# A change to a kernel

A Trainium2 kernel in raw Bass. Each change is traced through the code before it is run; then its result is given, and at the end why.

## The inputs

From the reference program:

~~~python
kernel_name = 'mk_gnn_ffn_d2_gnn_r32_28da9c'
~~~

The reference program's inputs, by name, type and shape:

~~~text
x: float32 [256, 512]
src: int32 [4352]
dst: int32 [4352]
edge_attr_128: float32 [4352, 128]
L0_gnn_W: float32 [512, 512]
L0_gnn_b: float32 [512]
L0_gnn_diffusion_weights: float32 [4]
L0_ffn_gw1: float32 [512, 256]
L0_ffn_gb1: float32 [256]
L0_ffn_gw2: float32 [256, 8]
L0_ffn_gb2: float32 [8]
L0_ffn_we1: float32 [8, 512, 1024]
L0_ffn_be1: float32 [8, 1024]
L0_ffn_we2: float32 [8, 1024, 512]
L0_ffn_be2: float32 [8, 512]
L1_gnn_W1: float32 [512, 640]
L1_gnn_b1: float32 [512]
L1_gnn_W2: float32 [512, 512]
L1_gnn_b2: float32 [512]
L1_gnn_W_ih: float32 [1536, 512]
L1_gnn_W_hh: float32 [1536, 512]
L1_gnn_b_ih: float32 [1536]
L1_gnn_b_hh: float32 [1536]
L1_gnn_gamma: float32 [512]
L1_gnn_beta: float32 [512]
L1_gnn_run_mean: float32 [512]
L1_gnn_run_var: float32 [512]
L1_ffn_router_w: float32 [512, 8]
L1_ffn_router_b: float32 [8]
L1_ffn_Wi: float32 [8, 512, 2048]
L1_ffn_Wh: float32 [8, 512, 2048]
L1_ffn_b: float32 [8, 2048]
L1_ffn_Wo: float32 [8, 512, 512]
L1_ffn_bo: float32 [8, 512]
~~~

## The kernel

This version passes the check below. Parts that the changes do not touch are left out, as marked.

~~~python
import numpy as np
import concourse.bass as bass
from concourse import mybir
from contextlib import ExitStack
P = 128
T = 256
NT = T // P
D = 512
KB = D // P
E = 8
MORE = 2 * T // (P + 1)
EDGES = 4352
ET = EDGES // P
C = 512
EPS = 1e-5
RAW = 4
SPL = 4
HOT0 = 16
GRP = 4
NG = -(-ET // GRP)
HOT1 = 5
GATH = 5
SUMS = 2
MSG = 3
EAHEAD = 3
EBANKS = 4
FFN_IN, FFN_OUT = 2, 2
LSTM_IN, LSTM_OUT = 3, 1
def moe_order(layer, n_in, n_out):
    order = []
    for step in range(E + 1):
        if step < E:
            order += [(layer, "in", step, c) for c in range(n_in)]
        if step >= 1:
            order += [(layer, "out", step - 1, c) for c in range(n_out)]
    return order
FFN_ORDER = moe_order("ffn", FFN_IN, FFN_OUT)
LSTM_ORDER = moe_order("lstm", LSTM_IN, LSTM_OUT)
EC = FFN_IN + FFN_OUT
GNN_ORDER = [("gnn", "W1")] + [("gnn", "Whh", g) for g in range(3)] + [("gnn", "W2")] \
    + [("gnn", "Wih", g) for g in range(3)]
ORDER = [("L0", "W")] + FFN_ORDER + GNN_ORDER + LSTM_ORDER
CHUNK = {key: n for n, key in enumerate(ORDER)}
def moe_store(layer, n_in):
    return [(layer, "in", e, c) if c < n_in else (layer, "out", e, c - n_in)
            for e in range(E) for c in range(EC)]
STORE = [("L0", "W")] + moe_store("ffn", FFN_IN) + GNN_ORDER + moe_store("lstm", LSTM_IN)
PLACE = {key: n for n, key in enumerate(STORE)}
def build(nc, A, out, node_rows):
    f32, f32r, bf16, i32, u32 = (mybir.dt.float32, mybir.dt.float32r, mybir.dt.bfloat16,
                                 mybir.dt.int32, mybir.dt.uint32)
    ALU = mybir.AluOpType
    ACT = mybir.ActivationFunctionType
    AX = mybir.AxisListType.X
    ctx = ExitStack()
    with ctx:
        def sb(name, shape, dt=f32, stack=ctx):
            return stack.enter_context(nc.sbuf_tensor(name, shape, dt))
        def sem(name):
            return ctx.enter_context(nc.semaphore(name))
# ... lines 61 to 79 left out
        iota_b = sb("iota_b", [P, T], bf16)
        more_i = [sb(f"more_i{i}", [P, 1 + MORE], i32) for i in range(2)]
        rw = sb("rw", [P, KB, E])
        gb = sb("gb", [P, 2, E])
        with ExitStack() as st:
            g0_src_f = sb("g0_src_f", [P, ET], f32, st)
            g0_S = sb("g0_S", [P, HOT0, T], bf16, st)
# ... lines 87 to 101 left out
        with ExitStack() as st:
# ... lines 103 to 111 left out
            G = sb("G", [P, 2, NT, P], f32r, st)
            GT = sb("GT", [P, 3, T], f32r, st)
# ... lines 114 to 137 left out
            rank = sb("rank", [P, E], f32, st)
            picked = sb("picked", [P, MORE, E], f32, st)
            prod = sb("prod", [P, 2 * NT, E], f32, st)
            ids = sb("ids", [P, 1 + MORE], f32, st)
            more_pc = sb("more_pc", [P, MORE, 2 * NT], f32, st)
            sel_m = sb("sel_m", [2 * E, 2, P], f32, st)
            sel_more = sb("sel_more", [2 * E, MORE, P], f32r, st)
            b_raw = sb("b_raw", [2 * E, 3 * C], f32, st)
            b_out = sb("b_out", [E, D], f32, st)
            gw1 = sb("gw1", [P, KB, 256], f32, st)
            gb1 = sb("gb1", [P, 2], f32, st)
            gw2 = sb("gw2", [P, 2, E], f32, st)
        with ExitStack() as st:
            g1_xT_hi = sb("g1_xT_hi", [P, NT, KB, P], f32r, st)
            g1_xT_lo = sb("g1_xT_lo", [P, NT, KB, P], f32r, st)
# ... lines 153 to 159 left out
            galpha = sb("galpha", [4, 1], f32, st)
            with ExitStack() as st2:
                ea = sb("ea", [P, 3, GRP * P], f32, st2)
                ea_hi = sb("ea_hi", [P, 2, GRP * P], f32r, st2)
# ... lines 164 to 167 left out
                m_lo = sb("m_lo", [P, MSG, D], f32r, st2)
            with ExitStack() as st2:
                pad = sb("pad0", [P, 7, GRP * P], f32, st2)
                gb_raw = sb("gb_raw", [4, 3 * D], f32, st2)
                g1_it = sb("g1_it", [4, 3, P], f32, st2)
                g1_t = sb("g1_t", [4, 3, P], f32, st2)
            with ExitStack() as st2:
                S1 = sb("S1", [P, NT, D], f32, st2)
                agg = sb("agg", [P, NT, D], f32, st2)
# ... lines 177 to 187 left out
        B = [ctx.enter_context(nc.psum_tensor(f"bank{i}", [P, C], f32)) for i in range(8)]
        def quarters(bank):
            return bank[:, :].rearrange("p (k t) -> p k t", k=KB)
        def diffusion_bank(step, n):
            return 2 + NT * (step % 2) + n
# ... lines 193 to 211 left out
            def __init__(self, eng, s):
                self.eng, self.s, self.n = eng, s, 0
            def __call__(self, ins):
                self.n += 1
                ins.then_inc(self.s, 1)
                self.eng.wait_ge(self.s, self.n)
        def both_tiles(eng, n, first_tile, value, chunk):
            if n == 0:
                eng.wait_ge(first_tile, value)
            else:
                eng.wait_ge(chunk_used, chunk + 1)
        class Run:
            def __init__(self, name, layer):
# ... lines 225 to 232 left out
                self.xe_cut = sem(f"{name}_xe_cut")
                self.gt_sb = sem(f"{name}_gt_sb")
                self.gates = sem(f"{name}_gates")
                self.h_ok = sem(f"{name}_h_ok")
# ... lines 237 to 247 left out
            def chunk(self, kind, e, c):
                if e >= E:
                    return self.end + EC * (e - E) + (c if kind == "in" else self.n_in + c)
                return self.base + self.at[(self.tag, kind, e, c)]
            def used(self, q):
                return (chunk_used, q + 1) if q < self.end else (self.more_used, q - self.end + 1)
            def lo(self, q):
                return (lo_cut, q + 1) if q < self.end else (self.more_lo, q - self.end + 1)
            def last_in(self, e):
                return self.chunk("in", e, self.n_in - 1)
            def last_out(self, e):
                return self.chunk("out", e, self.n_out - 1)
        ffn, lstm = Run("ffn", 0), Run("lstm", 1)
        gate = {n: sem(f"gate_{n}") for n in (
            "hid_ps", "hid_sb", "lg_ps", "shift", "exp", "d", "dexp", "mask", "pos_ps", "route",
            "combT", "more", "xn_cut", "par", "rows")}
        g0 = {n: sem(f"g0_{n}") for n in ("hot", "used", "cnt", "turn_ps", "adj", "h_ps",
                                          "cur", "cut", "lo", "ps", "xT_hi", "wh")}
# ... lines 266 to 276 left out
        def _(sp):
# ... lines 278 to 280 left out
            def load(n, former_cut, arrived, source):
                if former_cut:
                    sp.wait_ge(*former_cut)
                sp.dma_start(raw[n % RAW][:, :, :], source).then_inc(arrived, 16)
            def main(keys):
                for key in keys:
                    n = CHUNK[key]
                    load(n, (lo_cut, n - RAW + 1) if n >= RAW else None, raw_in[n % RAW],
                         weights[PLACE[key], :, :, :])
            def more(run):
                sp.wait_ge(gate["more"], run.layer + 1)
                table = more_i[run.layer]
                number = sp.value_load(table[0:1, 0:1], min_val=0, max_val=MORE)
                for job in range(MORE):
                    with sp.If(number > job):
                        expert = sp.value_load(table[0:1, 1 + job:2 + job], min_val=0, max_val=E - 1)
                        for c in range(EC):
                            q = EC * job + c
                            first = PLACE[(run.tag, "in", 0, 0)] + c
                            load(run.end + q, run.lo(run.end + q - RAW), run.more_in[q % RAW],
                                 weights[bass.ds(expert * EC + first, 1), :, :, :]
                                 .rearrange("a p k c -> (a p) k c"))
                for job in range(MORE):
                    with sp.If(number > job):
                        sp.wait_ge(run.more_lo, EC * (job + 1))
            def edge_attr(g):
                if g >= 3:
                    sp.wait_ge(g1["ea_hi"], g - 2)
                    sp.wait_ge(g1["ea_lo"], g - 2)
                n = min(GRP, ET - g * GRP) * P
                sp.dma_start(ea[:, g % 3, 0:n], A["ea"][:, g * GRP * P:g * GRP * P + n]).then_inc(ea_in[g % 3], 16)
            main([("L0", "W")] + FFN_ORDER)
            more(ffn)
            main(GNN_ORDER[0:4])
            sp.wait_ge(layer_done, 2)
# ... lines 316 to 320 left out
            main(LSTM_ORDER)
            more(lstm)
            sp.wait_ge(layer_done, 4)
            sp.dma_start(out.rearrange("(n p) d -> p n d", p=P), x[:, :, :]).then_inc(out_done, 16)
# ... lines 325 to 335 left out
            def root(layer):
                pool.wait_ge(var_ok, layer + 1)
                pool.tensor_tensor(rstd[:, :], var_eps[:, :], minus_half[:, :], ALU.pow).then_inc(rstd_ok, 1)
            root(0)
            bn_link = Chain(pool, pool_chain)
            def moe_params(b_in, b_o):
                n = b_in.shape[1]
                pool.dma_start(b_raw[0:E, 0:n], b_in).then_inc(par1, 16)
                pool.dma_start(b_raw[E:2 * E, 0:n], b_in).then_inc(par1, 16)
                pool.dma_start(b_out[:, :], b_o).then_inc(par1, 16)
# ... lines 346 to 374 left out
            def hot(t):
                if t >= HOT1:
                    pool.wait_ge(g1["sum_ps"], t - HOT1 + 1)
                pool.tensor_scalar(onehot[:, t % HOT1, :], iota_t[:, :], dst_f[:, t:t + 1], None,
                                   ALU.is_equal).then_inc(g1["hot_even"], 1)
# ... lines 380 to 398 left out
        def _(act):
            def cut_hi(n):
                act.wait_ge(raw_in[n % RAW], 16 * (n // RAW + 1))
                if n >= SPL:
                    act.wait_ge(chunk_used, n - SPL + 1)
                act.activation(whi[n % SPL][:, :, :], raw[n % RAW][:, :, :], ACT.Copy).then_inc(hi_cut, 1)
            def more_hi(run, q):
                act.wait_ge(run.more_in[(q - run.end) % RAW], 16 * ((q - run.end) // RAW + 1))
                act.wait_ge(*run.used(q - SPL))
                act.activation(whi[q % SPL][:, :, :], raw[q % RAW][:, :, :], ACT.Copy)\
                   .then_inc(run.more_hi, 1)
            done = [0]
            def cut_to(n):
                while done[0] < n:
                    cut_hi(done[0])
                    done[0] += 1
            def xT_copy(layer, dst):
                for n in range(NT):
                    act.wait_ge(xt_ps, NT * layer + n + 1)
                    act.activation(dst[:, n, :, :], quarters(B[5 - n]), ACT.Copy).then_inc(xt_sb, 1)
            def experts(run):
                def cuts(upto):
                    cut_to(min(upto, run.base + len(run.order)))
                def xe(e):
                    act.wait_ge(run.gather_ps, e + 1)
                    act.activation(xe_hi[:, :, :], quarters(B[6]), ACT.Copy).then_inc(run.xe_cut, 1)
                def outputs(e):
                    act.wait_ge(*run.used(run.last_out(e)))
                    act.wait_ge(run.gt_sb, e + 1)
                    act.activation(y_hi[:, :], B[7][:, :], ACT.Copy,
                                   scale=wslot[:, e % 3:e % 3 + 1]).then_inc(run.y_cut, 1)
                def turned(e):
                    for b in range(run.banks_h):
                        act.wait_ge(run.hT_ps, run.banks_h * e + b + 1)
                        act.activation(hT_hi[:, KB * b:KB * b + KB, :], quarters(B[5 - b]),
                                       ACT.Copy).then_inc(run.hT_hi, 1)
                def results(e):
                    if run.layer == 0:
                        for c in range(2):
                            act.wait_ge(*run.used(run.chunk("in", e, c)))
                            act.activation(act3[:, c, :], B[2 + c][:, :], ACT.Gelu).then_inc(run.h_ok, 1)
                        return
                    for c, f in ((0, ACT.Sigmoid), (1, ACT.Tanh), (2, ACT.Sigmoid)):
                        act.wait_ge(*run.used(run.chunk("in", e, c)))
                        act.activation(act3[:, c, :], B[2 + c][:, :], f).then_inc(run.gates, 1)
                        if e + 1 < E and c < 2:
                            cuts(run.chunk("in", e, c) + SPL + 1)
                    act.wait_ge(run.h_ok, 2 * e + 1)
                    act.activation(act3[:, 1, :], act3[:, 0, :], ACT.Tanh).then_inc(run.gates, 1)
                def more_cuts(first, upto):
                    for q in range(max(first, run.end), upto):
                        more_hi(run, q)
                cuts(run.base + SPL)
                xe(0)
                for step in range(E):
                    if step >= 2:
                        outputs(step - 2)
                    if step >= 1:
                        turned(step - 1)
                    if step >= 2:
                        cuts(run.last_out(step - 2) + SPL + 1)
                    results(step)
                    if step + 1 < E:
                        xe(step + 1)
                    cuts(run.last_in(step) + SPL + 1)
                act.wait_ge(gate["more"], run.layer + 1)
                number = act.value_load(more_i[run.layer][0:1, 0:1], min_val=0, max_val=MORE)
                outputs(E - 2)
                turned(E - 1)
                with act.If(number > 0):
                    more_cuts(run.end, run.last_out(E - 2) + SPL + 1)
                    xe(E)
                outputs(E - 1)
                for e in range(E, E + MORE):
                    with act.If(number > e - E):
                        more_cuts(run.last_out(E - 2) + SPL + 1 if e == E else run.chunk("out", e, 0),
                                  run.last_out(e) + 1)
                        results(e)
                    if e + 1 < E + MORE:
                        with act.If(number > e + 1 - E):
                            xe(e + 1)
                    with act.If(number > e - E):
                        turned(e)
                    if e + 1 < E + MORE:
                        with act.If(number > e + 1 - E):
                            more_cuts(run.chunk("in", e + 1, 0), run.last_in(e + 1) + 1)
                    with act.If(number > e - E):
                        outputs(e)
            cut_to(1)
            for n in range(NT):
                act.wait_ge(xt_ps, n + 1)
                act.activation(g0_xT_hi[:, n, :, :], quarters(B[5 - n]), ACT.Copy).then_inc(g0["xT_hi"], 1)
            cut_to(2)
            for i in range(3):
                for n in range(NT):
                    act.wait_ge(g0["cur"], NT * i + n + 1)
                    act.activation(g0_hi[:, n, :], g0_cur[:, n, :], ACT.Copy).then_inc(g0["cut"], 1)
                if i == 0:
                    for n in range(NT):
                        for j in range(3):
                            act.activation(g0_wh[:, j, n, :], g0_h[:, n, :], ACT.Copy,
                                           scale=g0_w[:, 2 - j:3 - j]).then_inc(g0["wh"], 1)
                    cut_to(4)
            act.wait_ge(g1["bn"], 1)
            act.activation(g2v[:, :], g2v[:, :], ACT.Sqrt).then_inc(g1["bn"], 1)
            def gating(nth):
                act.wait_ge(xn_ok, NT * (2 * nth - 1) + NT)
                xT_copy(2 * nth - 1, xnT)
                cut_to(SPL if nth == 1 else CHUNK[LSTM_ORDER[0]] + SPL)
                act.activation(xn_hi[:, :, :], xn[:, :, :], ACT.Copy).then_inc(gate["xn_cut"], 1)
                act.wait_ge(par1, PAR1[nth - 1])
                n = 2 * C if nth == 1 else 3 * C
                act.activation(b_hi[:, 0:n], b_raw[:, 0:n], ACT.Copy).then_inc(gate["xn_cut"], 1)
                if nth == 1:
                    for b in range(2):
                        act.wait_ge(gate["hid_ps"], b + 1)
                        act.activation(hid[:, b, :], B[2 + b][:, 0:T],
                                       ACT.Relu, bias=gb1[:, b:b + 1]).then_inc(gate["hid_sb"], 1)
                    act.wait_ge(gate["shift"], 1)
                    act.activation(pr[:, :, :], lg[:, :, :], ACT.Exp).then_inc(gate["exp"], 1)
                act.wait_ge(gate["d"], nth)
                act.activation(tw[:, :, 1], tw[:, :, 0], ACT.Exp).then_inc(gate["dexp"], 1)
            gating(1)
            experts(ffn)
            first = CHUNK[("gnn", "W1")]
            cut_to(first + 2)
            for n in range(NT):
                act.wait_ge(xt_ps, 2 * NT + n + 1)
                act.activation(g1_xT_hi[:, n, :, :], quarters(B[5 - n]), ACT.Copy).then_inc(xt_sb, 1)
            act.wait_ge(par2, 16 * 7)
            act.activation(w1e_hi[:, :], w1e[:, :], ACT.Copy).then_inc(g1["w1e_hi"], 1)
            cut_to(first + 3)
            act.wait_ge(par3, 16 * 4)
            act.activation(gb_rows[:, :], gb_raw[:, :], ACT.Copy).then_inc(g1["rows"], 1)
            cut_to(first + SPL)
            def ea_cut(g):
                n = min(GRP, ET - g * GRP) * P
                act.wait_ge(ea_in[g % 3], 16 * (g // 3 + 1))
                if g >= 2:
                    act.wait_ge(g1["e_ps"], GRP * (g - 1))
                act.activation(ea_hi[:, g % 2, 0:n], ea[:, g % 3, 0:n], ACT.Copy).then_inc(g1["ea_hi"], 1)
            ea_cut(0)
            ea_cut(1)
            def gh_copy(g, n):
                both_tiles(act, n, g1["gh_ps"], g + 1, CHUNK[("gnn", "Whh", g)])
                act.activation(gh[:, n, g, :], B[(6, 2, 4)[g] + n][:, :], ACT.Copy).then_inc(g1["gh_sb"], 1)
# ... lines 545 to 579 left out
        def _(dve):
            link = Chain(dve, dve_chain)
            def cut_lo(n):
                dve.wait_ge(hi_cut, n + 1)
                dve.tensor_tensor(wlo[n % SPL][:, :, :], raw[n % RAW][:, :, :],
                                  whi[n % SPL][:, :, :].bitcast(f32), ALU.subtract).then_inc(lo_cut, 1)
            def more_lo(run, q):
                dve.wait_ge(run.more_hi, q - run.end + 1)
                dve.tensor_tensor(wlo[q % SPL][:, :, :], raw[q % RAW][:, :, :],
                                  whi[q % SPL][:, :, :].bitcast(f32), ALU.subtract).then_inc(run.more_lo, 1)
            done = [0]
            def cut_to(n):
                while done[0] < n:
                    cut_lo(done[0])
                    done[0] += 1
            def layernorm(layer, meanwhile=None):
                for n in range(NT):
                    link(dve.bn_stats(stats[:, n, :], x[:, n, :]))
                for n in range(NT):
                    link(dve.bn_aggr(mv[:, n, :], stats[:, n, :]))
                dve.tensor_scalar(var_eps[:, :], mv[:, :, 1], EPS, None, ALU.add).then_inc(var_ok, 1)
                if meanwhile:
                    cut_to(meanwhile)
                dve.wait_ge(rstd_ok, layer + 1)
                for n in range(NT):
                    dve.tensor_scalar(xn[:, n, :], x[:, n, :], mv[:, n, 0:1], rstd[:, n:n + 1],
                                      ALU.subtract, ALU.mult).then_inc(xn_ok, 1)
# ... lines 607 to 622 left out
            def edge_hots(first, last):
                for t in range(first, last):
                    if t >= HOT0:
                        dve.wait_ge(g0["used"], t - HOT0 + 1)
                    dve.tensor_scalar(g0_S[:, t % HOT0, :], iota_b[:, :], g0_src_f[:, t:t + 1], None,
                                      ALU.is_equal)
                    dve.tensor_scalar(g0_D[:, t % HOT0, :], iota_b[:, :], dst_f[:, t:t + 1], None,
                                      ALU.is_equal).then_inc(g0["hot"], 1)
# ... lines 631 to 730 left out
            def bias_rows(nth):
                n = (2 if nth == 1 else 3) * C
                dve.wait_ge(gate["xn_cut"], 2 * nth)
                dve.scalar_tensor_tensor(out=b_rows[:, 0:n], in0=b_hi[:, 0:n].bitcast(f32),
                                         scalar=alpha[:, 0:1], in1=b_raw[:, 0:n],
                                         op0=ALU.mult, op1=ALU.add).then_inc(gate["rows"], 1)
            def more_experts(nth):
                dve.wait_ge(gate["route"], nth)
                link(dve.tensor_tensor_scan(rank[:, :], tri[:, P:P + E], over[:, :], 0.0, ALU.mult, ALU.add))
                for job in range(MORE):
                    link(dve.scalar_tensor_tensor(out=picked[:, job, :], in0=rank[:, :], scalar=job + 1.0,
                                                  in1=over[:, :], op0=ALU.is_equal, op1=ALU.mult))
                    link(dve.tensor_tensor(prod[:, 0, :], picked[:, job, :], iota_t[:, 0:E], ALU.mult))
                    link(dve.tensor_reduce(ids[:, 1 + job:2 + job], prod[:, 0, :], AX, ALU.add))
                link(dve.tensor_copy(ids[:, 0:1], rank[:, E - 1:E]))
                dve.tensor_copy(more_i[nth - 1][:, :], ids[:, :]).then_inc(gate["more"], 1)
                dve.wait_ge(gate["more"], nth)
            def experts(run):
                more_link = Chain(dve, more_chain[run.layer])
                def cuts(upto):
                    cut_to(min(upto, run.base + len(run.order)))
                def build_g(e):
                    if e >= 2:
                        dve.wait_ge(run.turn_ps, e - 1)
                    for n in range(NT):
                        slot = posm[:, n, e:e + 1] if e < E else more_pc[:, e - E, n:n + 1]
                        ins = dve.tensor_scalar(G[:, e % 2, n, :], iota_t[:, 0:P] if e < E else iota_t[:, P:T],
                                                slot, None, ALU.is_equal)
                    ins.then_inc(run.g_built, 1)
                def xe(e):
                    dve.wait_ge(run.xe_cut, 2 * e + 1)
                    dve.tensor_tensor(xe_lo[:, :, :], quarters(B[6]), xe_hi[:, :, :].bitcast(f32),
                                      ALU.subtract).then_inc(run.xe_cut, 1)
                    dve.wait_ge(run.turn_ps, e + 1)
                    dve.tensor_copy(GT[:, e % 3, :], B[5][:, 0:T])
                    dve.tensor_copy(wslot[:, e % 3:e % 3 + 1], B[5][:, T:T + 1]).then_inc(run.gt_sb, 1)
                def outputs(e):
                    dve.wait_ge(run.y_cut, 2 * e + 1)
                    dve.wait_ge(run.gt_sb, e + 1)
                    dve.scalar_tensor_tensor(out=y_lo[:, :], in0=B[7][:, :], scalar=wslot[:, e % 3:e % 3 + 1],
                                             in1=y_hi[:, :].bitcast(f32), op0=ALU.mult,
                                             op1=ALU.subtract).then_inc(run.y_cut, 1)
                def turned(e):
                    for b in range(run.banks_h):
                        dve.wait_ge(run.hT_hi, run.banks_h * e + b + 1)
                        dve.tensor_tensor(hT_lo[:, KB * b:KB * b + KB, :], quarters(B[5 - b]),
                                          hT_hi[:, KB * b:KB * b + KB, :].bitcast(f32),
                                          ALU.subtract).then_inc(run.hT_lo, 1)
                def results(e):
                    if run.layer == 1:
                        if e + 1 < E:
                            cuts(run.chunk("in", e, 0) + SPL + 1)
                        dve.wait_ge(run.gates, 4 * e + 2)
                        dve.tensor_tensor(act3[:, 0, :], act3[:, 0, :], act3[:, 1, :], ALU.mult)\
                           .then_inc(run.h_ok, 1)
                        if e + 1 < E:
                            cuts(run.chunk("in", e, 1) + SPL + 1)
                        dve.wait_ge(run.gates, 4 * e + 4)
                        dve.tensor_tensor(act3[:, 2, :], act3[:, 2, :], act3[:, 1, :], ALU.mult)\
                           .then_inc(run.h_ok, 1)
                def more_cuts(first, upto):
                    for q in range(max(first, run.end), upto):
                        more_lo(run, q)
                def prepare(e):
                    job = e - E
                    for n in range(NT):
                        for i, table in enumerate((posm, comb)):
                            ins = dve.tensor_tensor(prod[:, NT * i + n, :], table[:, n, :],
                                                    picked[:, job, :], ALU.mult)
                    more_link(ins)
                    more_link(dve.tensor_reduce(more_pc[:, job, :], prod[:, :, :], AX, ALU.add))
                    expert = ids[0:2 * E, 1 + job:2 + job]
                    dve.tensor_scalar(sel_m[:, 0, :], sel_v[:, 0, :], expert, None, ALU.is_equal)
                    more_link(dve.tensor_scalar(sel_m[:, 1, :], sel_v[:, 0, :], float(E), expert,
                                                ALU.subtract, ALU.is_equal))
                    more_link(dve.tensor_tensor(sel_more[:, job, :], sel_m[:, 0, :], sel_m[:, 1, :], ALU.max))
                    build_g(e)
                build_g(0)
                build_g(1)
                bias_rows(run.layer + 1)
                cuts(run.base + SPL)
                xe(0)
                more_experts(run.layer + 1)
                for step in range(E):
                    if step >= 2:
                        outputs(step - 2)
                    if step >= 1:
                        turned(step - 1)
                    if step >= 2:
                        cuts(run.last_out(step - 2) + SPL + 1)
                    results(step)
                    if step + 1 < E:
                        xe(step + 1)
                    if step + 2 < E:
                        build_g(step + 2)
                    if step == 0:
                        comb_turned(run.layer + 1)
                    cuts(run.last_in(step) + SPL + 1)
                    if run.layer == 0 and step == 3:
                        dve.wait_ge(g1["bn"], 2)
                        dve.reciprocal(g2v[:, :], g2v[:, :]).then_inc(g1["bn"], 1)
                number = dve.value_load(more_i[run.layer][0:1, 0:1], min_val=0, max_val=MORE)
                outputs(E - 2)
                turned(E - 1)
                with dve.If(number > 0):
                    prepare(E)
                    more_cuts(run.end, run.last_out(E - 2) + SPL + 1)
                    xe(E)
                outputs(E - 1)
                for e in range(E, E + MORE):
                    if e + 1 < E + MORE:
                        with dve.If(number > e + 1 - E):
                            prepare(e + 1)
                    with dve.If(number > e - E):
                        more_cuts(run.last_out(E - 2) + SPL + 1 if e == E else run.chunk("out", e, 0),
                                  run.last_out(e) + 1)
                        results(e)
                    if e + 1 < E + MORE:
                        with dve.If(number > e + 1 - E):
                            xe(e + 1)
                    with dve.If(number > e - E):
                        turned(e)
                    if e + 1 < E + MORE:
                        with dve.If(number > e + 1 - E):
                            more_cuts(run.chunk("in", e + 1, 0), run.last_in(e + 1) + 1)
                    with dve.If(number > e - E):
                        outputs(e)
                dve.wait_ge(run.sum_ps, E)
                for e in range(E, E + MORE):
                    with dve.If(number > e - E):
                        dve.wait_ge(run.sum_ps, e + 1)
                for n in range(NT):
                    link(dve.tensor_tensor(x[:, n, :], x[:, n, :], B[n][:, :], ALU.add))
            def comb_turned(nth):
                dve.wait_ge(gate["combT"], 2 * nth - 1)
                dve.tensor_copy(combT[:, :], B[7][0:E, 0:T]).then_inc(gate["combT"], 1)
            gating(1)
            experts(ffn)
            dve.drain().then_inc(layer_done, 1)
            layernorm(2)
            first = CHUNK[("gnn", "W1")]
            cut_to(first + 1)
            dve.wait_ge(xt_sb, 3 * NT)
            for n in range(NT):
                dve.tensor_tensor(g1_xT_lo[:, n, :, :], quarters(B[5 - n]),
                                  g1_xT_hi[:, n, :, :].bitcast(f32), ALU.subtract).then_inc(xt_sb, 1)
            cut_to(first + 2)
            dve.wait_ge(gate["par"], 2)
            link(dve.tensor_scalar(galpha[:, :], node_id[0:4, 0:1], 2.0, -1.0, ALU.is_ge, ALU.mult))
            for i, row in ((2, 0.0), (1, 1.0)):
                link(dve.tensor_scalar(g1_t[:, i, :], g1_it[:, i, :], row, None, ALU.is_equal))
                link(dve.scalar_tensor_tensor(out=gsel[:, i, :], in0=g1_it[:, i, :], scalar=row + 2.0,
                                              in1=g1_t[:, i, :], op0=ALU.is_equal, op1=ALU.max))
            dve.tensor_scalar(gsel[:, 0, :], g1_it[:, 0, :], 0.0, None, ALU.is_ge).then_inc(g1["gsel"], 1)
            dve.wait_ge(par2, 16 * 7)
            for n in range(NT):
                both_tiles(dve, n, g1["a_ps"], 1, CHUNK[("gnn", "W1")])
                dve.tensor_tensor(A_sb[:, n, :], B[2 + n][:, :], b1[:, :], ALU.add).then_inc(g1["a_sb"], 1)
            dve.wait_ge(g1["rows"], 1)
            dve.scalar_tensor_tensor(out=gb_rows[:, :], in0=gb_rows[:, :].bitcast(f32),
                                     scalar=galpha[:, 0:1], in1=gb_raw[:, :],
                                     op0=ALU.mult, op1=ALU.add).then_inc(g1["rows"], 1)
            cut_to(first + SPL)
            dve.wait_ge(g1["w1e_hi"], 1)
            dve.tensor_tensor(w1e_lo[:, :], w1e[:, :], w1e_hi[:, :].bitcast(f32), ALU.subtract)\
               .then_inc(g1["w1e_lo"], 1)
            def ea_cut(g):
                n = min(GRP, ET - g * GRP) * P
                dve.wait_ge(g1["ea_hi"], g + 1)
                dve.tensor_tensor(ea_lo[:, g % 2, 0:n], ea[:, g % 3, 0:n],
                                  ea_hi[:, g % 2, 0:n].bitcast(f32), ALU.subtract).then_inc(g1["ea_lo"], 1)
# ... lines 902 to 904 left out
            def m_cut(t):
                dve.wait_ge(g1["m_hi"], t + 1)
                dve.scalar_tensor_tensor(out=m_lo[:, t % MSG, :], in0=mp[:, t % SUMS, :], scalar=0.0,
                                         in1=m_hi[:, t % MSG, :].bitcast(f32), op0=ALU.max,
                                         op1=ALU.subtract).then_inc(g1["m_lo"], 1)
            def hot(t):
                if t >= HOT1:
                    dve.wait_ge(g1["sum_ps"], t - HOT1 + 1)
                dve.tensor_scalar(onehot[:, t % HOT1, :], iota_t[:, :], dst_f[:, t:t + 1], None,
                                  ALU.is_equal).then_inc(g1["hot_odd"], 1)
# ... lines 915 to 975 left out
        def _(pe):
            def mm3(ps, xh, xl, wh, wl, first, last):
                pe.matmul(ps, xh, wh, start=first, stop=False)
                pe.matmul(ps, xh, wl, start=False, stop=False)
                return pe.matmul(ps, xl, wh, start=False, stop=last)
            def has_chunk(n):
                pe.wait_ge(lo_cut, n + 1)
            def turn_x(layer):
                for n in range(NT):
                    pe.wait_ge(xn_ok, NT * layer + n + 1)
                    for k in range(KB):
                        ins = pe.transpose(quarters(B[5 - n])[:, k, :], xn[:, n, k * P:(k + 1) * P], ident)
                    ins.then_inc(xt_ps, 1)
            pe.wait_ge(consts_ok, 1)
            turn_x(0)
            pe.wait_ge(xt_sb, NT)
            has_chunk(0)
            for n in range(NT):
                for k in range(KB):
                    ins = mm3(B[2 + n][:, :], g0_xT_hi[:, n, k, :], g0_xT_lo[:, n, k, :],
                              whi[0][:, k, :], wlo[0][:, k, :], k == 0, k == KB - 1)
                ins.then_inc(g0["h_ps"] if n == 0 else chunk_used, 1)
            for t in range(ET):
                pe.wait_ge(g0["hot"], t + 1)
                for n in range(NT):
                    ins = pe.matmul(B[n][:, 0:T], g0_S[:, t % HOT0, n * P:(n + 1) * P], g0_D[:, t % HOT0, :],
                                    start=t == 0, stop=t == ET - 1)
                ins.then_inc(g0["used"], 1)
            pe.wait_ge(g0["cnt"], NT)
            for a in range(NT):
                for b in range(NT):
                    ins = pe.transpose(B[6][:, b * T + a * P:b * T + (a + 1) * P],
                                       g0_cnt[:, a, b * P:(b + 1) * P], ident)
            ins.then_inc(g0["turn_ps"], 1)
            for i in range(3):
                for m in range(NT):
                    if i == 0:
                        pe.wait_ge(g0["adj"], m + 1)
                    pe.wait_ge(g0["lo"], NT * i + m + 1)
                    for n in range(NT):
                        lhs = g0_adj[:, m, n * P:(n + 1) * P]
                        ps = B[diffusion_bank(i, n)]
                        pe.matmul(ps[:, :], lhs, g0_hi[:, m, :], start=m == 0, stop=False)
                        ins = pe.matmul(ps[:, :], lhs, g0_lo[:, m, :], start=False, stop=m == NT - 1)
                        if m == NT - 1:
                            ins.then_inc(g0["ps"], 1)
            def gating(nth):
                turn_x(2 * nth - 1)
                pe.wait_ge(par1, PAR1[0])
                pe.wait_ge(xt_sb, NT * 2 if nth == 1 else 5 * NT)
                if nth == 1:
                    for b in range(2):
                        for k in range(KB):
                            ins = pe.matmul(B[2 + b][:, 0:T].rearrange("p (n t) -> p n t", n=NT),
                                            gw1[:, k, b * P:(b + 1) * P], xnT[:, :, k, :],
                                            start=k == 0, stop=k == KB - 1)
                        ins.then_inc(gate["hid_ps"], 1)
                    pe.wait_ge(gate["hid_sb"], 2)
                for n in range(NT):
                    for k in range(2 if nth == 1 else KB):
                        lhs = hid[:, k, n * P:(n + 1) * P] if nth == 1 else xnT[:, n, k, :]
                        rhs = gw2[:, k, :] if nth == 1 else rw[:, k, :]
                        ins = pe.matmul(B[6][:, n * E:(n + 1) * E], lhs, rhs, start=k == 0,
                                        stop=k == (2 if nth == 1 else KB) - 1)
                ins.then_inc(gate["lg_ps"], 1)
                pe.wait_ge(gate["mask"], nth)
                pe.matmul(B[6][:, 32:32 + E], tri[:, 0:P], mask[:, 0, :], start=True, stop=True)
                pe.matmul(B[6][:, 32 + E:32 + 2 * E], tri[:, P:T], mask[:, 0, :], start=True, stop=False)
                pe.matmul(B[6][:, 32 + E:32 + 2 * E], tri[:, 0:P], mask[:, 1, :], start=False, stop=True)
                pe.matmul(B[6][:, 64:64 + E], tri[:, P:T], mask[:, 0, :], start=True, stop=False)
                pe.matmul(B[6][:, 64:64 + E], tri[:, P:T], mask[:, 1, :], start=False, stop=True)\
                  .then_inc(gate["pos_ps"], 1)
            def biases(nth):
                pe.wait_ge(gate["route"], nth)
                for n in range(NT):
                    ins = pe.matmul(B[7][0:E, n * P:(n + 1) * P], comb[:, n, :], ident, start=True, stop=True)
                ins.then_inc(gate["combT"], 1)
                pe.wait_ge(gate["combT"], 2 * nth)
                for n in range(NT):
                    pe.matmul(B[n][:, :], combT[:, n * P:(n + 1) * P], b_out[:, :], start=True, stop=False,
                              skip_group_check=True)
            def experts(run):
                def gather(e):
                    pe.wait_ge(run.g_built, e + 1)
                    if e >= 1:
                        pe.wait_ge(run.xe_cut, 2 * e)
                        pe.wait_ge(run.gt_sb, e)
                        if e >= 2:
                            pe.wait_ge(run.hT_lo, run.banks_h * (e - 1))
                    for k in range(KB):
                        for n in range(NT):
                            pe.matmul(quarters(B[6])[:, k, :], xn_hi[:, n, k * P:(k + 1) * P],
                                      G[:, e % 2, n, :], start=n == 0, stop=False)
                            ins = pe.matmul(quarters(B[6])[:, k, :], xn_lo[:, n, k * P:(k + 1) * P],
                                            G[:, e % 2, n, :], start=False, stop=n == NT - 1)
                    ins.then_inc(run.gather_ps, 1)
                    for n in range(NT):
                        pe.transpose(B[5][:, n * P:(n + 1) * P], G[:, e % 2, n, :].bitcast(f32), ident)
                    for n in range(NT):
                        weight = comb[:, n, e:e + 1] if e < E else more_pc[:, e - E, NT + n:NT + n + 1]
                        ins = pe.matmul(B[5][:, T:T + 1], G[:, e % 2, n, :].bitcast(f32),
                                        weight, start=n == 0, stop=n == NT - 1)
                    ins.then_inc(run.turn_ps, 1)
                def first_product(e):
                    if e == 0:
                        pe.wait_ge(gate["rows"], run.layer + 1)
                    pe.wait_ge(run.xe_cut, 2 * e + 2)
                    for c in range(run.n_in):
                        if e >= 1 and c == 0:
                            pe.wait_ge(run.h_ok, 2 * e)
                        q = run.chunk("in", e, c)
                        pe.wait_ge(*run.lo(q))
                        rows = sel[:, e, :] if e < E else sel_more[:, e - E, :]
                        pe.matmul(B[2 + c][:, :], rows, b_rows[:, c * C:(c + 1) * C],
                                  start=True, stop=False)
                        for k in range(KB):
                            ins = mm3(B[2 + c][:, :], xe_hi[:, k, :], xe_lo[:, k, :],
                                      whi[q % SPL][:, k, :], wlo[q % SPL][:, k, :], False, k == KB - 1)
                        ins.then_inc(run.used(q)[0], 1)
                def weighted_sum(e):
                    pe.wait_ge(run.y_cut, 2 * e + 2)
                    pe.wait_ge(run.gt_sb, e + 1)
                    for n in range(NT):
                        lhs = GT[:, e % 3, n * P:(n + 1) * P]
                        pe.matmul(B[n][:, :], lhs, y_hi[:, :], start=False, stop=False,
                                  skip_group_check=True)
                        ins = pe.matmul(B[n][:, :], lhs, y_lo[:, :], start=False,
                                        stop=e >= E - 1, skip_group_check=True)
                    ins.then_inc(run.sum_ps, 1)
                def second_product(e):
                    pe.wait_ge(run.hT_lo, run.banks_h * (e + 1))
                    if e >= 1:
                        pe.wait_ge(run.y_cut, 2 * e)
                    for c in range(run.n_out):
                        q = run.chunk("out", e, c)
                        pe.wait_ge(*run.lo(q))
                        for k in range(KB):
                            ins = mm3(B[7][:, :], hT_hi[:, c * KB + k, :], hT_lo[:, c * KB + k, :],
                                      whi[q % SPL][:, k, :], wlo[q % SPL][:, k, :],
                                      c == 0 and k == 0, c == run.n_out - 1 and k == KB - 1)
                        ins.then_inc(run.used(q)[0], 1)
                def turn_h(e, gathered):
                    pe.wait_ge(run.h_ok, 2 * (e + 1))
                    pe.wait_ge(run.gt_sb, gathered)
                    for b in range(run.banks_h):
                        for k in range(KB):
                            h = act3[:, b if run.layer == 0 else 2, k * P:(k + 1) * P]
                            ins = pe.transpose(quarters(B[5 - b])[:, k, :], h, ident)
                        ins.then_inc(run.hT_ps, 1)
                gather(0)
                for step in range(E):
                    first_product(step)
                    if step >= 2:
                        weighted_sum(step - 2)
                    if step + 1 < E:
                        gather(step + 1)
                    if step >= 1:
                        second_product(step - 1)
                    turn_h(step, min(step + 2, E))
                    if step == 0:
                        biases(run.layer + 1)
                pe.wait_ge(gate["more"], run.layer + 1)
                number = pe.value_load(more_i[run.layer][0:1, 0:1], min_val=0, max_val=MORE)
                weighted_sum(E - 2)
                with pe.If(number > 0):
                    gather(E)
                second_product(E - 1)
                with pe.If(number > 0):
                    first_product(E)
                weighted_sum(E - 1)
                for e in range(E, E + MORE):
                    if e + 1 < E + MORE:
                        with pe.If(number > e + 1 - E):
                            gather(e + 1)
                            pe.wait_ge(run.gt_sb, e + 2)
                    with pe.If(number > e - E):
                        turn_h(e, e + 1)
                        second_product(e)
                    if e + 1 < E + MORE:
                        with pe.If(number > e + 1 - E):
                            first_product(e + 1)
                    with pe.If(number > e - E):
                        weighted_sum(e)
            pe.wait_ge(layer_done, 1)
            gating(1)
            experts(ffn)
            pe.wait_ge(layer_done, 2)
            turn_x(2)
            q = CHUNK[("gnn", "W1")]
            pe.wait_ge(xt_sb, 4 * NT)
            has_chunk(q)
            for n in range(NT):
                for k in range(KB):
                    ins = mm3(B[2 + n][:, :], g1_xT_hi[:, n, k, :], g1_xT_lo[:, n, k, :],
                              whi[q % SPL][:, k, :], wlo[q % SPL][:, k, :], k == 0, k == KB - 1)
                ins.then_inc(g1["a_ps"] if n == 0 else chunk_used, 1)
            pe.wait_ge(g1["gsel"], 1)
            def whh(g, n):
                q = CHUNK[("gnn", "Whh", g)]
                has_chunk(q)
                ps = B[(6, 2, 4)[g] + n]
                if g == 1:
                    pe.wait_ge(g1["a_sb"], n + 1)
                for k in range(KB):
                    mm3(ps[:, :], g1_xT_hi[:, n, k, :], g1_xT_lo[:, n, k, :],
                        whi[q % SPL][:, k, :], wlo[q % SPL][:, k, :], k == 0, False)
                pe.wait_ge(g1["rows"], 2)
                ins = pe.matmul(ps[:, :], gsel[:, 0 if g < 2 else 1, :], gb_rows[:, g * D:(g + 1) * D],
                                start=False, stop=True)
                ins.then_inc(g1["gh_ps"] if n == 0 else chunk_used, 1)
            for g in range(2):
                for n in range(NT):
                    whh(g, n)
            pe.wait_ge(g1["w1e_lo"], 1)
            def edge_product(t):
                g, j = t // GRP, t % GRP
                if j == 0:
                    pe.wait_ge(g1["ea_lo"], g + 1)
                if t >= EBANKS:
                    pe.wait_ge(g1["mp"], t - EBANKS + 1)
                elif t == 0:
                    pe.wait_ge(g1["gh_sb"], 2 * NT)
                mm3(B[2 + t % EBANKS][:, :], ea_hi[:, g % 2, j * P:(j + 1) * P],
                    ea_lo[:, g % 2, j * P:(j + 1) * P], w1e_hi[:, :], w1e_lo[:, :], True, True)\
                    .then_inc(g1["e_ps"], 1)
            def edge_sum(t):
                pe.wait_ge(g1["m_lo"], t + 1)
                pe.wait_ge(g1["hot_odd"] if t % 2 else g1["hot_even"], t // 2 + 1)
                for n in range(NT):
                    lhs = onehot[:, t % HOT1, n * P:(n + 1) * P]
                    pe.matmul(B[n][:, :], lhs, m_hi[:, t % MSG, :], start=t == 0, stop=False)
                    ins = pe.matmul(B[n][:, :], lhs, m_lo[:, t % MSG, :], start=False, stop=t == ET - 1)
                ins.then_inc(g1["sum_ps"], 1)
# ... lines 1209 to 1250 left out
def kernel(**inputs):
# ... lines 1252 to 1257 left out
    def block(w, r, c):
        return w[r * C:(r + 1) * C, c * C:(c + 1) * C]
# ... lines 1260 to 1293 left out
    aps = {n[3:-5]: nc.dram_tensor(n, v.shape, _mybir.dt.from_np(v.dtype), kind="ExternalInput").ap()
           for n, v in arrays.items()}
    out = nc.dram_tensor("out_0_dram", (T, D), _mybir.dt.float32, kind="ExternalOutput").ap()
    node_rows = nc.dram_tensor("node_rows", (T, D), _mybir.dt.float32).ap()
# ... lines 1298 to 1301 left out
~~~

## The check

Each version is built for the chip and then run in the instruction-level simulator with its race detector on. The run must end, and the outputs must be finite and agree with the reference within bounds. A version can fail by a data race, a semaphore race, a deadlock, NaN or inf, wrong values, a read of memory that it has not written, or a refusal by the build. The simulator fills memory that was never written with NaN and refuses most reads of bytes that still belong to an earlier tile.

## Change 1, to the kernel above

~~~diff
--- before.py
+++ after.py
@@ -810,7 +810,9 @@
                 bias_rows(run.layer + 1)
                 cuts(run.base + SPL)
                 xe(0)
+                comb_turned(run.layer + 1)
                 more_experts(run.layer + 1)
+                number = dve.value_load(more_i[run.layer][0:1, 0:1], min_val=0, max_val=MORE)
                 for step in range(E):
                     if step >= 2:
                         outputs(step - 2)
@@ -823,17 +825,16 @@
                         xe(step + 1)
                     if step + 2 < E:
                         build_g(step + 2)
-                    if step == 0:
-                        comb_turned(run.layer + 1)
+                    if step == E - 1:
+                        with dve.If(number > 0):
+                            prepare(E)
                     cuts(run.last_in(step) + SPL + 1)
                     if run.layer == 0 and step == 3:
                         dve.wait_ge(g1["bn"], 2)
                         dve.reciprocal(g2v[:, :], g2v[:, :]).then_inc(g1["bn"], 1)
-                number = dve.value_load(more_i[run.layer][0:1, 0:1], min_val=0, max_val=MORE)
                 outputs(E - 2)
                 turned(E - 1)
                 with dve.If(number > 0):
-                    prepare(E)
                     more_cuts(run.end, run.last_out(E - 2) + SPL + 1)
                     xe(E)
                 outputs(E - 1)
@@ -1045,11 +1046,12 @@
                 pe.matmul(B[6][:, 64:64 + E], tri[:, P:T], mask[:, 0, :], start=True, stop=False)
                 pe.matmul(B[6][:, 64:64 + E], tri[:, P:T], mask[:, 1, :], start=False, stop=True)\
                   .then_inc(gate["pos_ps"], 1)
-            def biases(nth):
+            def turn_comb(nth):
                 pe.wait_ge(gate["route"], nth)
                 for n in range(NT):
                     ins = pe.matmul(B[7][0:E, n * P:(n + 1) * P], comb[:, n, :], ident, start=True, stop=True)
                 ins.then_inc(gate["combT"], 1)
+            def biases(nth):
                 pe.wait_ge(gate["combT"], 2 * nth)
                 for n in range(NT):
                     pe.matmul(B[n][:, :], combT[:, n * P:(n + 1) * P], b_out[:, :], start=True, stop=False,
@@ -1123,8 +1125,11 @@
                             ins = pe.transpose(quarters(B[5 - b])[:, k, :], h, ident)
                         ins.then_inc(run.hT_ps, 1)
                 gather(0)
+                turn_comb(run.layer + 1)
                 for step in range(E):
                     first_product(step)
+                    if step == 0:
+                        biases(run.layer + 1)
                     if step >= 2:
                         weighted_sum(step - 2)
                     if step + 1 < E:
@@ -1132,8 +1137,6 @@
                     if step >= 1:
                         second_product(step - 1)
                     turn_h(step, min(step + 2, E))
-                    if step == 0:
-                        biases(run.layer + 1)
                 pe.wait_ge(gate["more"], run.layer + 1)
                 number = pe.value_load(more_i[run.layer][0:1, 0:1], min_val=0, max_val=MORE)
                 weighted_sum(E - 2)
~~~

### Trace

1. The hunks in order.
 - DVE `experts`: `comb_turned` (reads `B[7][0:E, 0:T]`, writes `combT`, semaphore `gate["combT"]`) moves from step 0 to just after `xe(0)`.
 - DVE: `value_load` of `more_i` moves to just after `more_experts`.
 - DVE: `prepare(E)`, under `If(number > 0)`, moves into step E-1 = 7, before that step's last `cuts`. It touches `prod`, `more_pc`, `sel_m`, `sel_more`, `G` slot 0 and `g_built`.
 - PE: `biases` splits. `turn_comb` (wait on `route`, matmuls into B[7]) runs after `gather(0)`; the rest (B[0], B[1]) runs after `first_product(0)`, ahead of `turn_h(0)`.

2. Can the new order deadlock at the start of a layer? PE runs `gather(0)`, which needs `g_built` 1 from `build_g(0)`, then `turn_comb`, which needs `route` nth. DVE itself waited for `route` in `more_experts`. The increment lies in the left-out gating; `gather(0)` already reads `comb`, and a routing result has no printed dependence on anything in `experts`. DVE runs `build_g(0)`, `build_g(1)`, `bias_rows`, `cuts`, `xe(0)`, then waits `combT` >= 2nth-1. PE's `turn_comb` needs nothing from DVE after gating, so that wait is met. PE's `biases` then waits `combT` >= 2nth, which DVE supplies before `more_experts`. No cycle forms.

3. Values of `combT`: layer 0 has PE 0→1 and DVE 1→2; layer 1 has PE 2→3 and DVE 3→4. PE waited for 2 before it could issue its second increment, and DVE waits for 1 and 3. No different increment can satisfy either wait.

4. Is B[7] safe? `turn_comb` writes it earlier. Its next writer is `second_product(0)` in PE step 1, and PE has passed `combT` >= 2nth in step 0, so the DVE copy is finished. ACT's first read of B[7] is `outputs(0)`, later. For layer 1 the former users include the GNN products (`(6, 2, 4)[g] + n` gives 7); their readers feed x, and `gather(0)` follows the layer's `xn_ok` waits in `turn_x`. While DVE reads B[7], PE writes only banks 2 to 4 or waits.

5. Does `biases` read `b_out` before its DMA lands in layer 1? PE's gating waits only `PAR1[0]`, already met by then. The longer path: ACT waits `par1` >= `PAR1[nth - 1]` before `b_hi` and its `xn_cut` increment; DVE's `bias_rows` waits `xn_cut` >= 2nth and increments `rows`; `first_product(0)` waits `gate["rows"], run.layer + 1`. `biases` comes after it, so the load is ordered, at least as far as `PAR1`, defined out of view, counts it; that path also carried the old order.

6. B[0] and B[1]: `biases` starts them with `start=True`; the first accumulation is `weighted_sum(0)` in step 2, so nothing is cleared afterwards. `turn_h(0)` uses B[5] and B[4], disjoint. Earlier readers of B[0] and B[1] precede the layer norm. `combT` of layer 0 was read long before layer 1 writes it.

7. Is the early `value_load` ordered? `more_experts` ends with `dve.wait_ge(gate["more"], nth)` after the copy that increments it. Layer 1 has its own `more_i[1]`, so the word is settled. The number is then held across the eight unrolled steps, as it was already held across the later blocks.

8. `prepare(8)` in step 7: `prod` and `picked` were last accessed under `link`, each completed. `posm`, `comb` and `ids` have no later writer in the layer. `sel_more[:, 0]` and `more_pc[:, 0]` are read by PE only after `gather(8)` and `first_product(8)`. Layer 0's reads ended before DVE's final `sum_ps` waits.

9. Does `build_g(8)` overwrite a live G? 8 % 2 = 0, last read by `gather(6)`. The wait is `turn_ps` >= 7, and that seventh increment belongs to `gather(6)`, covering its transposes and weight column. `gather(7)` uses slot 1. `gather(6)` is issued in PE step 5 before `second_product(4)`; DVE at step 7 has already served `xe(7)`, so the wait is met without blocking. `g_built` goes 8→9, matching `gather(8)`.

10. Conditional counts: `more_link` counts only inside `If` bodies, and number > 0 is implied by every later job. `done` advances through `cuts`, outside the new `If`. With number 0, `g_built` stays 8 and nobody waits for 9.

11. Names: `comb_turned` is defined before `experts(ffn)` is called; `turn_comb` is in PE scope. Operands are unchanged; no allocation grows.

12. Weighing: no fault found. The riskiest new access is the earlier read of `b_out` by `biases`, closed by the `gate["rows"]` wait in `first_product(0)`; next is the G slot, closed by `turn_ps` >= 7. The forecast is a pass.

Verdict before the run: it passes the check (chance of passing: 92 in 100).

### Result

The version failed with a data race.

~~~text
PsumBankConflict: PSUM bank conflict (core 0): PE WRITE(bank5) and the earlier Activation READ(bank5) both use PSUM bank 5, partitions 0-31, and nothing orders them: the earlier instruction is Activation instruction #102 and engine PE is only synchronized with Activation instructions through #101.
Prior Instruction I-1026 : ACT Activation wait:S[ffn_hT_ps]>=15 out=[dt.float32r@hT_hi_set:[[1024, 128], [1, 512]]] in=[dt.float32@bank5_set:[[512, 128], [1, 512]], 0, 1, 0] func=ActivationFunctionType.Copy  update:S[ffn_hT_hi]++1
Current Instruction I-4236 :  PE Matmult out=[dt.float32@bank5_set:[[512, 128], [1, 128]]] in=[dt.float32@eye2_set:[[512, 128], [1, 128]], dt.float32@G_set:[[512, 128], [1, 128]]] start_tensor_calc=True stop_tensor_calc=True is_transpose=True tile_size=(128, 128) tile_position=(0, 0) 
~~~

## Trying a fix

`ffn_hT_ps` >= 15 is `2 * 7 + 0 + 1`: ACT's `turned(7)` copies bank 5. The PE instruction transposes `G` into `B[5]`; `gather(8)` follows `turn_h(7)`, but waits only for `hT_lo` >= `2 * (8 - 1)` = 14, the reads of `turn_h(6)`. Before the change `prepare(E)` followed DVE's `turned(E - 1)`, so `g_built` 9 implied all 16 increments of `hT_lo`. Moving `prepare(E)` into step 7 removed that order. PE must learn that both engines have read `B[5]` for expert 7: `hT_lo` 16 supplies it, since DVE waits for `hT_hi` first. The move can stay. Only `gather(E)` comes after the `turn_h` of its direct predecessor; `gather(9)` and later ones precede it, so `e - 1` fits them. The same wait mends the lstm run.

~~~diff
--- before.py
+++ after.py
@@ -1064,5 +1064,5 @@
                         pe.wait_ge(run.gt_sb, e)
                         if e >= 2:
-                            pe.wait_ge(run.hT_lo, run.banks_h * (e - 1))
+                            pe.wait_ge(run.hT_lo, run.banks_h * (e if e == E else e - 1))
                     for k in range(KB):
                         for n in range(NT):
~~~

`gather(8)` now waits for DVE's subtraction of expert 7, which follows ACT's copy, so both reads of bank 5 end first. DVE and ACT reach `turned(7)` needing only `turn_h(7)` and `second_product(6)`, both issued earlier, so no cycle forms; the old `g_built` 9 carried the same dependency. No count changes. The remaining risk is a hidden fault in the second layer, where the earlier `turn_comb` follows left-out users of `B[7]`. Chance of passing: 91 in 100.

The patched version passed the check.

The run confirms that `hT_lo` 16 orders `gather(8)` behind both reads of bank 5, and that the check finds no second fault; the patched version was not run on a chip. It cures the fault. The definition of `run.banks_h` is left out; the factor 2 for the ffn run agrees with the message, since a wait for `ffn_hT_ps` >= 15 before a read of bank 5 is `2 * 7 + 0 + 1`. The wait also holds back the B[6] matmuls of `gather(8)`, so their overlap with `turned(7)` stays forgone. The forecast's "needing only" is false: ACT's `cuts(run.last_in(step) + SPL + 1)` in step 7 also waits on chunks used by `first_product(7)`, issued earlier too.

## Why change 1 failed

The forecast of a pass was wrong. The rule: an engine's access to a PSUM bank must be ordered after every other engine's earlier access to the same bank and 32-partition quadrant, whichever semaphore or chain of waits carries the order. In the passing kernel that order reached PE through the `g_built` wait in `gather(8)`, a semaphore that on its face guards only `G`.

A chip would be exposed too (not run): the Trainium skill's PSUM page says overlapping PE and ACT accesses to one bank and quadrant raise an error, and the transpose could overwrite unread h.

The trace in hindsight. Step 9 failed. Step 8 rightly finds the operands of `prepare(8)` safe, but PE reads `more_pc[:, 0]` inside `gather(8)` and `sel_more[:, 0]` inside `first_product(8)`, not after them; the `g_built` 9 wait orders both. Step 9 closed the moved `build_g(8)` on its G slot and noted "`g_built` goes 8→9, matching `gather(8)`", without asking what else that count had ordered. It assumed the semaphore protected only `G`; the banks written by the waiting `gather(8)` were never listed. Evaluating `pe.wait_ge(run.hT_lo, run.banks_h * (e - 1))` at e = 8 would have shown the gap. Step 12 then named `b_out` and the G slot as the riskiest accesses and missed B[5]. The slot arithmetic itself in step 9 holds, and the patched version leaves `prepare(E)` where change 1 put it.

To carry over. When an increment is moved earlier on its engine, list the waits and the accesses that used to precede it, and check whether the waiting engine's other accesses, PSUM banks included, relied on them. Evaluate the consumer's remaining waits at the exact index, especially for a call outside the loop whose order differs.
